# DLRM forward pass with embedding lookup, pairwise dot products and MLP

A Trainium2 kernel in raw Bass, and a series of changes to it. Each change is traced through the code, then its result is given.

Five engine programs process 2048 samples as 8 groups of 256, ordered by explicit semaphores. GpSimd gathers the rows of 18 embedding tables by indirect DMA, and the sync engine loads ids, dense features and weights. The other 8 tables, of 1000 rows each, stay in SBUF as a high and a low F32R part and are read by one-hot matmuls. The tensor engine transposes the gathered rows, ScalarE copies them into `embed_t`, and matmuls into the two banks of `gram_ps` form the pairwise products, which ScalarE and VectorE copy into `units`. These pass through the DRAM buffer `bounce` into a packed layout for the MLP; the tensor, scalar and vector engines all walk the same `STEPS` lists.

## The inputs

The reference program's inputs, by name, type and shape:

~~~text
r_dense_features: float32 [2048, 128]
ids: int32 [2048, 26]
tbl_0: float32 [1000, 128]
tbl_1: float32 [125000, 128]
tbl_2: float32 [12500, 128]
tbl_3: float32 [1250, 128]
tbl_4: float32 [12500, 128]
tbl_5: float32 [1000, 128]
tbl_6: float32 [1250, 128]
tbl_7: float32 [1000, 128]
tbl_8: float32 [1000, 128]
tbl_9: float32 [1000, 128]
tbl_10: float32 [12500, 128]
tbl_11: float32 [1000, 128]
tbl_12: float32 [1250, 128]
tbl_13: float32 [1250, 128]
tbl_14: float32 [1250, 128]
tbl_15: float32 [1000, 128]
tbl_16: float32 [1000, 128]
tbl_17: float32 [12500, 128]
tbl_18: float32 [1250, 128]
tbl_19: float32 [1250, 128]
tbl_20: float32 [1000, 128]
tbl_21: float32 [1000, 128]
tbl_22: float32 [1250, 128]
tbl_23: float32 [1000, 128]
tbl_24: float32 [1250, 128]
tbl_25: float32 [12500, 128]
W_top1: float32 [607, 512]
b_top1: float32 [512]
W_top2: float32 [512, 256]
b_top2: float32 [256]
W_top3: float32 [256, 1]
~~~

## The kernel

This version passes the check below.

~~~python
from contextlib import ExitStack
import numpy as np
import concourse.bass as bass
from concourse import mybir
F32 = mybir.dt.float32
F32R = mybir.dt.float32r
F16 = mybir.dt.float16
I32 = mybir.dt.int32
ALU = mybir.AluOpType
ACT = mybir.ActivationFunctionType
P = 128
TABLES = 26
N = TABLES + 1
B = 2048
HOT_ROWS = 1000
HOT = 8
ROWS = [1000, 125000, 12500, 1250, 12500, 1000, 1250, 1000, 1000, 1000, 12500, 1000, 1250, 1250, 1250, 1000, 1000,
        12500, 1250, 1250, 1000, 1000, 1250, 1000, 1250, 12500]
HOT_TABLES = [f for f in range(TABLES) if ROWS[f] == HOT_ROWS][:HOT]
GATHERED_TABLES = [f for f in range(TABLES) if f not in HOT_TABLES]
GATHERED = len(GATHERED_TABLES)
FEATURES = [0] + [1 + f for f in GATHERED_TABLES + HOT_TABLES]
HOT_FEATURE = 1 + GATHERED
HOT_P = 125
HOT_STEPS = HOT_ROWS // HOT_P
HALF_STEPS = HOT_STEPS // 2
LOOKUPS = 2 * HOT
TILE_COUNT = B // P
GROUP = 256
GROUPS = B // GROUP
TILES = GROUP // P
SLOTS = 2 * TILES
HALF = N // 2
UNITS = HALF + 1
CHUNKS = 3
UNIT_P = UNITS * N // CHUNKS
H1, H2 = 512, 256
H1_CHUNKS, H2_CHUNKS = H1 // P, H2 // P
BLOCK = 4
BLOCK_COLS = BLOCK * N
TILE_BLOCKS = P // BLOCK
GROUP_BLOCKS = GROUP // BLOCK
BANK_BLOCKS = 512 // BLOCK_COLS
ROUND_BLOCKS = BANK_BLOCKS
TILE_ROUNDS = TILE_BLOCKS // ROUND_BLOCKS
ROUNDS = TILES * TILE_ROUNDS
PER_BANK = 4
TILE_BANKS = -(-HOT_FEATURE // PER_BANK)
TRANSPOSE_USES = TILES * TILE_BANKS
MLP_USES = H1_CHUNKS + H2_CHUNKS + 1
STEPS = [
    "B0 G0 H0 Q0 G1 H1 G2 Q1 H2 G3 H3 Q2 G4 H4 S0 Q3 W0 G5 H5 W1 M0 G6 W2 M1 G7 M2 Q4 M3 H6 M4 M5".split(),
    "G0 M6 H7 G1 Q0 H8 G2 H9 Q1 G3 H10 G4 H11 Q2 G5 H12 W3 Q3 G6 H13 W4 H14 G7 Q4 H15".split(),
]
LAST_STEPS = [
    "G0 G1 G2 G3 G4 G5 G6 G7 S0 M0 M1 M2 M3 Q0 M4 Q1 M5 Q2 M6 Q3 Q4".split(),
    "G0 G1 G2 G3 G4 G5 G6 G7".split(),
]
FIRST_STEPS = "H0 H1 H2 Q0 H3 H4 H5 Q1 H6 H7 H8 Q2 H9 H10 H11 Q3 H12 H13 Q4 H14 H15".split()
WIDE = 32
def dlrm_tower(nc, dense, ids, hot_ids, row_numbers, tables, w1_dense, w1_again, w1_units, b1, w2, b2, w3, identity, late_rows, bounce, y):
    ctx = ExitStack()
    with ctx:
        def sb(name, shape, dtype):
            return ctx.enter_context(nc.sbuf_tensor(name, shape, dtype))
        def ps(name, shape):
            return ctx.enter_context(nc.psum_tensor(name, shape, F32))
        def sem(name):
            return ctx.enter_context(nc.semaphore(name))
        identity_sb = sb("identity_sb", [P, P], F32)
        late_sb = sb("late_sb", [P, HALF], I32)
        w1d_sb = sb("w1d_sb", [P, H1], F32)
        w1u_hi = sb("w1u_hi", [UNIT_P, CHUNKS, H1], F32R)
        w1u_lo = sb("w1u_lo", [UNIT_P, CHUNKS, H1], F32R)
        w2_hi = sb("w2_hi", [P, H1_CHUNKS, H2], F32R)
        w2_lo = sb("w2_lo", [P, H1_CHUNKS, H2], F32R)
        w3_sb = sb("w3_sb", [P, H2_CHUNKS], F32)
        b1_sb = sb("b1_sb", [P, H1_CHUNKS], F32)
        b2_sb = sb("b2_sb", [P, H2_CHUNKS], F32)
        ids_sb = sb("ids_sb", [P, SLOTS, TABLES], I32)
        rows = sb("rows", [P, TILES, HOT_FEATURE, P], F32)
        hot_ids_sb = sb("hot_ids_sb", [P, B], F16)
        selector = sb("selector", [P, HOT], F16)
        row_numbers_sb = sb("row_numbers_sb", [HOT_P, HOT_STEPS], F32)
        table_hi = sb("table_hi", [HOT_P, HOT, HOT_STEPS, P], F32R)
        table_lo = sb("table_lo", [HOT_P, HOT, HOT_STEPS, P], F32R)
        one_hot = sb("one_hot", [HOT_P, 2, HALF_STEPS, GROUP], F32R)
        embed_t = sb("embed_t", [P, SLOTS, P, WIDE], F32)
        units = sb("units", [P, 2, UNITS, GROUP_BLOCKS], F32)
        packed_hi = sb("packed_hi", [UNIT_P, CHUNKS, GROUP], F32R)
        packed_lo = sb("packed_lo", [UNIT_P, CHUNKS, GROUP], F32R)
        hidden1_hi = sb("hidden1_hi", [P, H1_CHUNKS, GROUP], F32R)
        hidden1_lo = sb("hidden1_lo", [P, H1_CHUNKS, GROUP], F32R)
        scratch = sb("scratch", [P, 4, GROUP], F32)
        y_sb = sb("y_sb", [P, TILE_COUNT], F32)
        packed_raw = scratch[0:UNIT_P, 0:CHUNKS, :]
        hidden1_raw = scratch[:, 0:2, :]
        hidden2 = scratch[:, 2:4, :]
        y_rows = scratch[0:TILE_COUNT, 0, 0:P]
        raw_tables = []
        for k in range(HOT):
            place = embed_t[0:HOT_P, TILES:SLOTS].rearrange("p t b f -> p (t b f)")
            at = place[:, k * HOT_STEPS * P:(k + 1) * HOT_STEPS * P]
            raw_tables.append(at.rearrange("p (j d) -> p j d", d=P))
        landing = [scratch[:, 0:2, :].rearrange("p c b -> p (c b)"), scratch[:, 2:4, :].rearrange("p c b -> p (c b)"),
                   units[:, 1].rearrange("p k q -> p (k q)")[:, 0:H1]]
        w1a_sb = landing[2]
        transpose_ps = ps("transpose_ps", [P, 2, PER_BANK, P])
        gram_ps = ps("gram_ps", [P, 2, 512])
        hot_ids_ps = ps("hot_ids_ps", [P, 512])
        hot_ps = ps("hot_ps", [P, 512])
        mlp_ps = ps("mlp_ps", [P, 2, 512])
        weights_loaded = sem("weights_loaded")
        pieces_loaded = sem("pieces_loaded")
        const_loaded = sem("const_loaded")
        ids_loaded = [sem(f"ids_loaded{i}") for i in range(SLOTS)]
        gathered = [[sem(f"gathered{i}_{u}") for u in range(TILE_BANKS)] for i in range(TILES)]
        dense_loaded = [sem(f"dense_loaded{i}") for i in range(TILES)]
        raw_loaded = [sem(f"raw_loaded{k}") for k in range(HOT)]
        hi_split = sem("hi_split")
        lo_split = sem("lo_split")
        hot_ids_zeroed = sem("hot_ids_zeroed")
        hot_ids_loaded = sem("hot_ids_loaded")
        selector_ready = sem("selector_ready")
        hot_ids_ready = sem("hot_ids_ready")
        one_hot_ready = sem("one_hot_ready")
        hot_ready = sem("hot_ready")
        hot_copied = sem("hot_copied")
        padding_zeroed = sem("padding_zeroed")
        weights_hi = sem("weights_hi")
        weights_lo = sem("weights_lo")
        w1_summed = sem("w1_summed")
        gathers_begun = sem("gathers_begun")
        rounds_begun = sem("rounds_begun")
        transposed = sem("transposed")
        embed_copied = sem("embed_copied")
        gram_ready = sem("gram_ready")
        late_copied = sem("late_copied")
        early_copied = sem("early_copied")
        units_stored = sem("units_stored")
        units_packed = sem("units_packed")
        units_hi = sem("units_hi")
        units_lo = sem("units_lo")
        hidden1_split = sem("hidden1_split")
        mlp_ready = sem("mlp_ready")
        mlp_copied = sem("mlp_copied")
        y_stored = sem("y_stored")
        pieces = [(landing[c][0:UNIT_P], w1u_hi[:, c, :], w1u_lo[:, c, :]) for c in range(CHUNKS)]
        pieces.append((scratch[:, :, :], w2_hi[:, :, :], w2_lo[:, :, :]))
        def features(u):
            return range(PER_BANK * u, min(HOT_FEATURE, PER_BANK * (u + 1)))
        def gathers(u):
            return [f for f in features(u) if f > 0]
        def gram_slot(i):
            return gram_ps[:, i % 2, 0:BANK_BLOCKS * BLOCK_COLS].rearrange("p (q s m) -> p q s m", s=BLOCK, m=N)
        def unit_slot(buf, s, r, first, last):
            at = units[32 * s:32 * s + 32, buf, first:last, r * ROUND_BLOCKS:(r + 1) * ROUND_BLOCKS]
            return at.rearrange("p k q -> p q k")
        block = ctx.enter_context(nc.Block())
        @block.sync
        def _(sp):
            def load_ids(t, slot):
                sp.dma_start(ids_sb[:, slot, :], ids[bass.ds(t * P, P), :]).then_inc(ids_loaded[slot], 16)
            def load_dense(t, t2):
                sp.dma_start(rows[:, t2, 0, :], dense[bass.ds(t * P, P), :]).then_inc(dense_loaded[t2], 16)
            def load_hot_table(k):
                sp.dma_start(raw_tables[k], tables[HOT_TABLES[k]].rearrange("(p j) d -> p j d", p=HOT_P)).then_inc(
                    raw_loaded[k], 16)
            def pack(g, buf):
                sp.wait_ge(early_copied, ROUNDS * (g + 1))
                for s in range(BLOCK):
                    sp.dma_start(bounce.rearrange("(n k) (s q) -> s n k q", n=N, s=BLOCK)[s],
                                 units[32 * s:32 * s + N, buf, :, :]).then_inc(units_stored, 16)
                sp.wait_ge(units_stored, 16 * BLOCK * (g + 1))
                sp.dma_start(packed_raw, bounce.rearrange("(p c) b -> p c b", c=CHUNKS)).then_inc(units_packed, 16)
            def group(g, buf, loads=(True, True)):
                for t2 in range(TILES):
                    if loads[0]:
                        sp.wait_ge(transposed, TRANSPOSE_USES * g + TILE_BANKS * (t2 + 1))
                        load_dense(TILES * (g + 1) + t2, t2)
                    if loads[1]:
                        load_ids(TILES * (g + 2) + t2, buf * TILES + t2)
                pack(g, buf)
            load_ids(0, 0)
            sp.dma_start(identity_sb[:, :], identity).then_inc(const_loaded, 16)
            sp.dma_start(row_numbers_sb[:, :], row_numbers).then_inc(const_loaded, 16)
            load_hot_table(0)
            load_hot_table(1)
            for slot in range(1, SLOTS):
                load_ids(slot, slot)
            for t2 in range(TILES):
                load_dense(t2, t2)
            sp.dma_start(late_sb[:, :], late_rows).then_inc(const_loaded, 16)
            for k in range(2, HOT):
                load_hot_table(k)
            for c in range(CHUNKS):
                sp.dma_start(pieces[c][0], w1_units.rearrange("(p c) h -> c p h", c=CHUNKS)[c]).then_inc(pieces_loaded, 16)
            sp.dma_start(w1d_sb[:, :], w1_dense).then_inc(weights_loaded, 16)
            sp.dma_start(b1_sb[:, :], b1).then_inc(weights_loaded, 16)
            sp.dma_start(b2_sb[:, :], b2).then_inc(weights_loaded, 16)
            sp.dma_start(w3_sb[:, :], w3).then_inc(weights_loaded, 16)
            sp.wait_ge(weights_lo, CHUNKS)
            sp.dma_start(scratch[:, :, :], w2.rearrange("(c p) h -> p c h", p=P)).then_inc(weights_loaded, 16)
            sp.dma_start(w1a_sb, w1_again).then_inc(weights_loaded, 16)
            with sp.Fori(0, GROUPS // 2 - 1) as i:
                group(2 * i, 0)
                group(2 * i + 1, 1)
            group(GROUPS - 2, 0, loads=(True, False))
            group(GROUPS - 1, 1, loads=(False, False))
            sp.wait_ge(mlp_copied, MLP_USES * GROUPS + 2)
            sp.dma_start(y.rearrange("(t p) c -> t (p c)", p=P), y_rows).then_inc(y_stored, 16)
            sp.wait_ge(y_stored, 16)
        @block.gpsimd
        def _(pool):
            def gather(i, slot, first):
                t2 = slot % TILES
                pool.wait_ge(ids_loaded[slot], 16 * (i + 1))
                if not first:
                    pool.sem_inc(gathers_begun, 1)
                for u in range(TILE_BANKS):
                    if not first:
                        pool.wait_ge(transposed, TILE_BANKS * (SLOTS * i + slot - TILES) + u + 1)
                        pool.sem_inc(gathers_begun, 1)
                    for f in gathers(u):
                        table = GATHERED_TABLES[f - 1]
                        nc.gpsimd.indirect_dma_start(
                            rows[:, t2, f, :], None, tables[table],
                            bass.IndirectOffsetOnAxis(ids_sb[:, slot, table:table + 1], 0)).then_inc(gathered[t2][u], 16)
            pool.wait_ge(hot_ids_zeroed, 1)
            nc.gpsimd.dma_start(hot_ids_sb[0:HOT, :], hot_ids).then_inc(hot_ids_loaded, 16)
            for slot in range(SLOTS):
                gather(0, slot, slot < TILES)
            with pool.Fori(1, TILE_COUNT // SLOTS) as i:
                for slot in range(SLOTS):
                    gather(i, slot, False)
        def next_tile(g, buf, t2):
            return (g, buf, 1) if t2 == 0 else (g + 1, 1 - buf, 0)
        @block.scalar
        def _(act):
            def embed_copy(g, buf, t2, u):
                use = t2 * TILE_BANKS + u
                act.wait_ge(transposed, TRANSPOSE_USES * g + use + 1)
                f = features(u)
                out = embed_t[:, buf * TILES + t2, :, f[0]:f[-1] + 1].rearrange("p b n -> p n b")
                nc.scalar.copy(out, transpose_ps[:, use % 2, 0:len(f), :]).then_inc(embed_copied, 1)
            def mlp_copy(g, buf, m):
                act.wait_ge(mlp_ready, MLP_USES * g + m + 1)
                src = mlp_ps[:, m % 2, 0:GROUP]
                if m < H1_CHUNKS:
                    if m >= 2:
                        act.wait_ge(hidden1_split, H1_CHUNKS * g + m - 1)
                    nc.scalar.activation(hidden1_raw[:, m % 2, :], src, ACT.Relu, bias=b1_sb[:, m:m + 1])
                    nc.scalar.activation(hidden1_hi[:, m, :], src, ACT.Relu, bias=b1_sb[:, m:m + 1]).then_inc(mlp_copied, 1)
                elif m < H1_CHUNKS + H2_CHUNKS:
                    c = m - H1_CHUNKS
                    nc.scalar.activation(hidden2[:, c, :].rearrange("p (q s) -> p s q", s=BLOCK),
                                         src.rearrange("p (s q) -> p s q", s=BLOCK),
                                         ACT.Relu, bias=b2_sb[:, c:c + 1]).then_inc(mlp_copied, 1)
                else:
                    nc.scalar.copy(y_sb[:, bass.ds(g * TILES, TILES)], src[:, 0:TILES]).then_inc(mlp_copied, 1)
            def units_upper(g):
                act.wait_ge(units_packed, 16 * (g + 1))
                nc.scalar.copy(packed_hi[:, :, :], packed_raw).then_inc(units_hi, 1)
            def late_columns(g, buf, r):
                act.wait_ge(gram_ready, ROUNDS * g + r + 1)
                for s in range(BLOCK):
                    last = nc.scalar.copy(unit_slot(buf, s, r, 0, UNITS), gram_slot(r)[32 * s:32 * s + 32, :, s, HALF:N])
                last.then_inc(late_copied, 1)
            def hot_copy(g, k, buf):
                act.wait_ge(hot_ready, LOOKUPS * g + 2 * (k + 1))
                out = embed_t[:, buf * TILES:(buf + 1) * TILES, :, HOT_FEATURE + k]
                nc.scalar.copy(out, hot_ps[:, 0:GROUP].rearrange("p (t b) -> p t b", t=TILES)).then_inc(hot_copied, 1)
            def group(g, buf, steps, mlp_before=True):
                for t2 in range(TILES):
                    for step, n in [(x[0], int(x[1:])) for x in steps[t2]]:
                        if step == "G":
                            late_columns(g, buf, t2 * TILE_ROUNDS + n)
                        elif step == "Q":
                            embed_copy(*next_tile(g, buf, t2), n)
                        elif step == "H" and n % 2 == 1:
                            hot_copy(g + 1, n // 2, 1 - buf)
                        elif step == "S" and mlp_before:
                            units_upper(g - 1)
                        elif step == "M" and mlp_before:
                            mlp_copy(g - 1, 1 - buf, n)
                        elif step == "W" and not mlp_before and n < len(pieces):
                            weights_upper(n)
            act.sem_inc(mlp_copied, 1)
            def split_hi(k):
                act.wait_ge(raw_loaded[k], 16)
                nc.scalar.copy(table_hi[:, k], raw_tables[k]).then_inc(hi_split, 1)
            def weights_upper(n):
                if n < CHUNKS:
                    act.wait_ge(pieces_loaded, 16 * CHUNKS)
                else:
                    act.wait_ge(weights_loaded, 16 * 6)
                loaded, hi, _ = pieces[n]
                nc.scalar.copy(hi, loaded).then_inc(weights_hi, 1)
            split_hi(0)
            for step, n in [(x[0], int(x[1:])) for x in FIRST_STEPS]:
                if step == "H" and n % 2 == 0 and n // 2 + 1 < HOT:
                    split_hi(n // 2 + 1)
                elif step == "H" and n % 2 == 1:
                    hot_copy(0, n // 2, 0)
                elif step == "Q":
                    embed_copy(0, 0, 0, n)
            group(0, 0, STEPS, False)
            with act.Fori(0, GROUPS // 2 - 1) as i:
                group(2 * i + 1, 1, STEPS)
                group(2 * i + 2, 0, STEPS)
            group(GROUPS - 1, 1, LAST_STEPS)
            units_upper(GROUPS - 1)
            for m in range(MLP_USES):
                mlp_copy(GROUPS - 1, 1, m)
            act.wait_ge(mlp_ready, MLP_USES * GROUPS + 1)
            nc.scalar.copy(y_rows, mlp_ps[0:TILE_COUNT, 1, 0:P]).then_inc(mlp_copied, 1)
        @block.vector
        def _(dve):
            def early_columns(g, buf, r):
                dve.wait_ge(late_copied, ROUNDS * g + r + 1)
                dve.sem_inc(rounds_begun, 1)
                for s in range(BLOCK):
                    rows_taken = late_sb[32 * s:32 * s + 32, None, :].to_broadcast([32, BANK_BLOCKS, HALF])
                    last = nc.vector.copy_predicated(unit_slot(buf, s, r, 1, UNITS), rows_taken,
                                                     gram_slot(r)[32 * s:32 * s + 32, :, s, 0:HALF])
                last.then_inc(early_copied, 1)
            def make_one_hot(g, n, first=False):
                k, half = n // 2, n % 2
                if not first:
                    dve.wait_ge(hot_ready, LOOKUPS * g + n - 1)
                if half == 0:
                    dve.wait_ge(hot_ids_ready, HOT * g + k + 1)
                steps = slice(half * HALF_STEPS, (half + 1) * HALF_STEPS)
                ids_over = hot_ids_ps[0:HOT_P, None, 0:GROUP].to_broadcast([HOT_P, HALF_STEPS, GROUP])
                numbers_over = row_numbers_sb[:, steps, None].to_broadcast([HOT_P, HALF_STEPS, GROUP])
                nc.vector.tensor_tensor(one_hot[:, half], ids_over, numbers_over, ALU.is_equal).then_inc(one_hot_ready, 1)
            def lower(whole, hi, lo):
                return nc.vector.tensor_tensor(lo, whole, hi.bitcast(F32), ALU.subtract)
            def split_lo(k):
                dve.wait_ge(hi_split, k + 1)
                lower(raw_tables[k], table_hi[:, k], table_lo[:, k]).then_inc(lo_split, 1)
            def units_lower(g):
                dve.wait_ge(units_hi, g + 1)
                lower(packed_raw, packed_hi[:, :, :], packed_lo[:, :, :]).then_inc(units_lo, 1)
            def hidden1_lower(g, m):
                dve.wait_ge(mlp_copied, MLP_USES * g + m + 2)
                lower(hidden1_raw[:, m % 2, :], hidden1_hi[:, m, :], hidden1_lo[:, m, :]).then_inc(hidden1_split, 1)
            def group(g, buf, steps, mlp_before=True):
                for t2 in range(TILES):
                    for step, n in [(x[0], int(x[1:])) for x in steps[t2]]:
                        if step == "G":
                            early_columns(g, buf, t2 * TILE_ROUNDS + n)
                        elif step == "B":
                            make_one_hot(g + 1, 0)
                        elif step == "H" and n + 1 < LOOKUPS:
                            make_one_hot(g + 1, n + 1)
                        elif step == "S" and mlp_before:
                            units_lower(g - 1)
                        elif step == "M" and mlp_before and n < H1_CHUNKS:
                            hidden1_lower(g - 1, n)
                        elif step == "W" and not mlp_before and n < len(pieces):
                            dve.wait_ge(weights_hi, n + 1)
                            lower(*pieces[n]).then_inc(weights_lo, 1)
                        elif step == "W" and not mlp_before and n == len(pieces):
                            dve.wait_ge(weights_loaded, 16 * 6)
                            nc.vector.tensor_tensor(w1d_sb[:, :], w1d_sb[:, :], w1a_sb, ALU.add).then_inc(w1_summed, 1)
            nc.vector.memset(hot_ids_sb[:, :], 0.0).then_inc(hot_ids_zeroed, 1)
            dve.wait_ge(const_loaded, 16 * 3)
            nc.vector.tensor_copy(selector[:, :], identity_sb[:, 0:HOT]).then_inc(selector_ready, 1)
            make_one_hot(0, 0, first=True)
            split_lo(0)
            for step, n in [(x[0], int(x[1:])) for x in FIRST_STEPS]:
                if step == "H" and n + 1 < LOOKUPS:
                    make_one_hot(0, n + 1, first=n == 0)
                if step == "H" and n % 2 == 0 and n // 2 + 1 < HOT:
                    split_lo(n // 2 + 1)
            dve.wait_ge(lo_split, HOT)
            for slot in range(SLOTS):
                last = nc.vector.memset(embed_t[:, slot, :, N:WIDE], 0.0)
            last.then_inc(padding_zeroed, 1)
            group(0, 0, STEPS, False)
            with dve.Fori(0, GROUPS // 2 - 1) as i:
                group(2 * i + 1, 1, STEPS)
                group(2 * i + 2, 0, STEPS)
            group(GROUPS - 1, 1, LAST_STEPS)
            units_lower(GROUPS - 1)
            for m in range(H1_CHUNKS):
                hidden1_lower(GROUPS - 1, m)
        @block.tensor
        def _(pe):
            def transposes(g, buf, t2, u, first=False):
                use = t2 * TILE_BANKS + u
                if u == 0:
                    pe.wait_ge(dense_loaded[t2], 16 * (g + 1))
                pe.wait_ge(gathered[t2][u], 16 * len(gathers(u)) * (g + 1))
                if not (first and use < 2):
                    pe.wait_ge(embed_copied, TRANSPOSE_USES * g + use - 1)
                for i, f in enumerate(features(u)):
                    last = nc.tensor.transpose(transpose_ps[:, use % 2, i, :], rows[:, t2, f, :], identity_sb[:, :])
                last.then_inc(transposed, 1)
            def broadcast_ids(g, k):
                nc.tensor.matmul(hot_ids_ps[0:HOT_P, 0:GROUP], selector[:, k:k + 1].to_broadcast([P, HOT_P]),
                                 hot_ids_sb[:, bass.ds(g * GROUP, GROUP)],
                                 start=True, stop=True).then_inc(hot_ids_ready, 1)
            def look_up(g, n, first=False):
                k, half = n // 2, n % 2
                pe.wait_ge(one_hot_ready, LOOKUPS * g + n + 1)
                if half == 1 and k + 1 < HOT:
                    broadcast_ids(g, k + 1)
                if half == 0 and first:
                    pe.wait_ge(lo_split, k + 1)
                if half == 0 and not (first and k == 0):
                    pe.wait_ge(hot_copied, HOT * g + k)
                for j in range(HALF_STEPS):
                    step = half * HALF_STEPS + j
                    for table in (table_hi, table_lo):
                        last = nc.tensor.matmul(hot_ps[:, 0:GROUP], table[:, k, step, :], one_hot[:, half, j, :],
                                                start=(step == 0 and table is table_hi),
                                                stop=(step == HOT_STEPS - 1 and table is table_lo))
                last.then_inc(hot_ready, 1)
            def gram(g, buf, t2, n, first):
                r = t2 * TILE_ROUNDS + n
                if n == 0:
                    done = (t2 + 1) * TILE_BANKS
                    pe.wait_ge(embed_copied, TRANSPOSE_USES * g + done)
                    pe.wait_ge(hot_copied, HOT * (g + 1))
                if not (first and r < 2):
                    pe.wait_ge(early_copied, ROUNDS * g + r - 1)
                slot = buf * TILES + t2
                for i in range(ROUND_BLOCKS):
                    b = n * ROUND_BLOCKS + i
                    last = nc.tensor.matmul(gram_ps[:, r % 2, i * BLOCK_COLS:(i + 1) * BLOCK_COLS],
                                            embed_t[:, slot, b * BLOCK:(b + 1) * BLOCK, :],
                                            embed_t[:, slot, b * BLOCK:(b + 1) * BLOCK, 0:N],
                                            start=True, stop=True)
                last.then_inc(gram_ready, 1)
            def dense_columns(buf):
                whole = embed_t[:, buf * TILES:(buf + 1) * TILES, :, 0]
                return whole.rearrange("p t (q s) -> p s t q", s=BLOCK)
            def three_products(out, w, x, start, stop):
                nc.tensor.matmul(out, w[0], x[0], start=start, stop=False)
                nc.tensor.matmul(out, w[0], x[1], start=False, stop=False)
                return nc.tensor.matmul(out, w[1], x[0], start=False, stop=stop)
            def mlp(g, buf, m):
                out = mlp_ps[:, m % 2, 0:GROUP]
                need = H1_CHUNKS + H2_CHUNKS if m == H1_CHUNKS + H2_CHUNKS else max(m - 1, 0)
                pe.wait_ge(mlp_copied, MLP_USES * g + need + 1)
                if m < H1_CHUNKS:
                    h = slice(m * P, (m + 1) * P)
                    nc.tensor.matmul(out, w1d_sb[:, h], dense_columns(buf), start=True, stop=False)
                    if m == 0:
                        pe.wait_ge(units_lo, g + 1)
                    for c in range(CHUNKS):
                        last = three_products(out, (w1u_hi[:, c, h], w1u_lo[:, c, h]),
                                              (packed_hi[:, c, :], packed_lo[:, c, :]), False, c == CHUNKS - 1)
                elif m < H1_CHUNKS + H2_CHUNKS:
                    if m == H1_CHUNKS:
                        pe.wait_ge(hidden1_split, H1_CHUNKS * (g + 1))
                    h = slice((m - H1_CHUNKS) * P, (m - H1_CHUNKS + 1) * P)
                    for c in range(H1_CHUNKS):
                        last = three_products(out, (w2_hi[:, c, h], w2_lo[:, c, h]),
                                              (hidden1_hi[:, c, :], hidden1_lo[:, c, :]), c == 0, c == H1_CHUNKS - 1)
                else:
                    for t in range(TILES):
                        for c in range(H2_CHUNKS):
                            last = nc.tensor.matmul(out[:, t:t + 1], hidden2[:, c, t * P:(t + 1) * P], w3_sb[:, c:c + 1],
                                                    start=(c == 0), stop=(c == H2_CHUNKS - 1))
                last.then_inc(mlp_ready, 1)
            def group(g, buf, steps, first=False):
                for t2 in range(TILES):
                    for step, n in [(x[0], int(x[1:])) for x in steps[t2]]:
                        if step == "G":
                            gram(g, buf, t2, n, first)
                        elif step == "Q":
                            transposes(*next_tile(g, buf, t2), n)
                        elif step == "B":
                            broadcast_ids(g + 1, 0)
                        elif step == "H":
                            look_up(g + 1, n)
                        elif step == "M" and not first:
                            mlp(g - 1, 1 - buf, n)
            pe.wait_ge(const_loaded, 16 * 3)
            pe.wait_ge(selector_ready, 1)
            pe.wait_ge(hot_ids_loaded, 16)
            broadcast_ids(0, 0)
            for step, n in [(x[0], int(x[1:])) for x in FIRST_STEPS]:
                if step == "H":
                    look_up(0, n, first=True)
                else:
                    transposes(0, 0, 0, n, first=True)
            pe.wait_ge(padding_zeroed, 1)
            group(0, 0, STEPS, first=True)
            pe.wait_ge(w1_summed, 1)
            pe.wait_ge(weights_loaded, 16 * 6)
            pe.wait_ge(weights_lo, len(pieces))
            with pe.Fori(0, GROUPS // 2 - 1) as i:
                group(2 * i + 1, 1, STEPS)
                group(2 * i + 2, 0, STEPS)
            group(GROUPS - 1, 1, LAST_STEPS)
            for m in range(MLP_USES):
                mlp(GROUPS - 1, 1, m)
            pe.wait_ge(mlp_copied, MLP_USES * GROUPS + 1)
            nc.tensor.transpose(mlp_ps[0:TILE_COUNT, 1, 0:P], y_sb[:, :], identity_sb[:, :]).then_inc(mlp_ready, 1)
def unit_rows():
    def pair(i, j):
        i, j = min(i, j), max(i, j)
        return P + i * N - i * (i + 1) // 2 + (j - i - 1)
    seen, rows = set(), -np.ones((N, UNITS), int)
    for k in range(UNITS):
        for n in range(N):
            m = k - 1 if k and k <= n < k + HALF else HALF + k
            row = pair(FEATURES[n], FEATURES[m]) if n != m else -1
            if row not in seen | {-1}:
                seen.add(row)
                rows[n, k] = row
    assert len(seen) == N * (N - 1) // 2
    return rows.reshape(-1)
def by_partition(x):
    return np.ascontiguousarray(x.reshape(-1, P).T)
def kernel(**inputs):
    import concourse.bacc as bacc
    from concourse.bass_utils import run_bass_kernel_spmd
    a = {name: np.asarray(x) for name, x in inputs.items()}
    pairs = P + N * (N - 1) // 2
    w1 = a["W_top1"]
    where = unit_rows()
    w1_units = np.zeros((UNITS * N, H1), w1.dtype)
    w1_units[where >= 0] = w1[where[where >= 0]]
    late = np.zeros((BLOCK, 32, HALF), np.int32)
    for k in range(1, UNITS):
        late[:, k:k + HALF, k - 1] = 1
    given = {
        "dense": a["r_dense_features"], "ids": a["ids"], "hot_ids": np.ascontiguousarray(a["ids"].T[HOT_TABLES]),
        "row_numbers": np.arange(HOT_ROWS, dtype=np.float32).reshape(HOT_P, HOT_STEPS),
        **{f"table{f}": a[f"tbl_{f}"] for f in range(TABLES)},
        "w1_dense": np.ascontiguousarray(w1[0:P]), "w1_again": np.ascontiguousarray(w1[pairs:]), "w1_units": w1_units,
        "b1": by_partition(a["b_top1"]), "w2": a["W_top2"], "b2": by_partition(a["b_top2"]), "w3": by_partition(a["W_top3"]),
        "identity": np.eye(P, dtype=np.float32), "late_rows": late.reshape(P, HALF),
    }
    nc = bacc.Bacc("TRN2", target_bir_lowering=False, num_devices=1)
    aps = {n: nc.dram_tensor(n, x.shape, mybir.dt.from_np(x.dtype), kind="ExternalInput").ap() for n, x in given.items()}
    y = nc.dram_tensor("y", (B, 1), F32, kind="ExternalOutput").ap()
    bounce = nc.dram_tensor("bounce", (UNITS * N, GROUP), F32, kind="Internal").ap()
    tables = [aps.pop(f"table{f}") for f in range(TABLES)]
    dlrm_tower(nc, tables=tables, bounce=bounce, y=y, **aps)
    result = run_bass_kernel_spmd(nc, [given], core_ids=[0])
    return result.results[0]["y"]
~~~

## The check

Each version is built for the chip and then run in the instruction-level simulator with its race detector on. The run must end, and the outputs must be finite and agree with the reference within bounds. A version can fail by a data race (a PSUM bank conflict among them), a semaphore race, a deadlock, NaN or inf, wrong values, a read of memory that it has not written, or a refusal by the build. The simulator fills memory that was never written with NaN and refuses most reads of bytes that still belong to an earlier tile.

## Change 1, to the kernel above

~~~diff
--- before.py
+++ after.py
@@ -49,7 +49,7 @@
 TRANSPOSE_USES = TILES * TILE_BANKS
 MLP_USES = H1_CHUNKS + H2_CHUNKS + 1
 STEPS = [
-    "B0 G0 H0 Q0 G1 H1 G2 Q1 H2 G3 H3 Q2 G4 H4 S0 Q3 W0 G5 H5 W1 M0 G6 W2 M1 G7 M2 Q4 M3 H6 M4 M5".split(),
+    "B0 G0 Q0 G1 H0 G2 H1 Q1 H2 G3 H3 Q2 G4 H4 S0 Q3 W0 G5 H5 W1 M0 G6 W2 M1 G7 M2 Q4 M3 H6 M4 M5".split(),
     "G0 M6 H7 G1 Q0 H8 G2 H9 Q1 G3 H10 G4 H11 Q2 G5 H12 W3 Q3 G6 H13 W4 H14 G7 Q4 H15".split(),
 ]
 LAST_STEPS = [
~~~

In the first half of `STEPS`, the change moves `H0` behind `Q0` and `G1`, and `H1` behind `G2`, for every engine that walks the list. Two things are to be checked: whether the new order leaves every wait among `look_up`, `hot_copy`, `make_one_hot` and `gram` reachable on each in-order engine, and whether `transposes` and `embed_copy` still alternate safely on `transpose_ps`.

The new half begins `B0 G0 Q0 G1 H0 G2 H1 Q1 H2 G3`, and the G, H and Q steps each keep their ascending order. At Hn, `look_up` n waits for one-hot n, which DVE issued at B0 or H(n-1). DVE's one-hot n+1 at Hn waits for lookups up to n-1; an even one also needs the `broadcast_ids` inside `look_up` n, which itself waits only for one-hot n. `hot_copy` at odd n waits for lookup n of that step. `gram` round r waits for `early_copied` of round r-2, and its `n == 0` waits name copies from earlier half-lists. Every wait points to an earlier step, or to the same step on an engine that does not wait back, so all are reachable.

`transpose_ps` has two banks, picked by `use % 2`. `transposes` waits for `embed_copied` at 10g + use - 1, so the copy of use - 2, the bank's last user, is done; 10 uses per group keep the parity. `embed_copy` waits for `transposed` at 10g + use + 1. `Q0`, now ahead of `H0`, is use 5: it needs 10g + 4 copies, all issued before this half, and its loads wait only on earlier groups.

Verdict: it passes the check.

Result: the version passed the check.

## Change 2, on top of change 1

~~~diff
--- before.py
+++ after.py
@@ -352,8 +352,9 @@
                             early_columns(g, buf, t2 * TILE_ROUNDS + n)
                         elif step == "B":
                             make_one_hot(g + 1, 0)
-                        elif step == "H" and n + 1 < LOOKUPS:
-                            make_one_hot(g + 1, n + 1)
+                            make_one_hot(g + 1, 1)
+                        elif step == "H" and n + 2 < LOOKUPS:
+                            make_one_hot(g + 1, n + 2)
                         elif step == "S" and mlp_before:
                             units_lower(g - 1)
                         elif step == "M" and mlp_before and n < H1_CHUNKS:
@@ -369,11 +370,12 @@
             nc.vector.tensor_copy(selector[:, :], identity_sb[:, 0:HOT]).then_inc(selector_ready, 1)
             make_one_hot(0, 0, first=True)
             split_lo(0)
+            make_one_hot(0, 1, first=True)
             for step, n in [(x[0], int(x[1:])) for x in FIRST_STEPS]:
-                if step == "H" and n + 1 < LOOKUPS:
-                    make_one_hot(0, n + 1, first=n == 0)
                 if step == "H" and n % 2 == 0 and n // 2 + 1 < HOT:
                     split_lo(n // 2 + 1)
+                if step == "H" and n + 2 < LOOKUPS:
+                    make_one_hot(0, n + 2)
             dve.wait_ge(lo_split, HOT)
             for slot in range(SLOTS):
                 last = nc.vector.memset(embed_t[:, slot, :, N:WIDE], 0.0)
@@ -418,6 +420,9 @@
                                                 start=(step == 0 and table is table_hi),
                                                 stop=(step == HOT_STEPS - 1 and table is table_lo))
                 last.then_inc(hot_ready, 1)
+                if half == 0 and k + 1 < HOT:
+                    pe.wait_ge(one_hot_ready, LOOKUPS * g + n + 2)
+                    broadcast_ids(g, k + 1)
             def gram(g, buf, t2, n, first):
                 r = t2 * TILE_ROUNDS + n
                 if n == 0:
~~~

The change makes the vector engine build one-hot halves two lookups ahead and adds to `look_up` a `broadcast_ids` call after the first half of every table but the last. Two things are to be checked: whether each write of `hot_ids_ps` is ordered against every `make_one_hot` read, with `hot_ids_ready` counting one per table, and whether `make_one_hot` overwrites a `one_hot` half only after its lookup has finished.

`hot_ids_ps` fills one 2 KiB PSUM bank. `look_up` keeps its `if half == 1 and k + 1 < HOT:` broadcast and gains another after those first halves, so tables 1 to 7 are written twice. A group raises `hot_ids_ready` by 1 + 7 × 2 = 15, while `make_one_hot` counts `HOT * g + k + 1`, 8 per group.

At the start, `broadcast_ids(0, 0)` makes the count 1, and `look_up(0, 0)` ends with the broadcast of table 1, which makes it 2. `look_up(0, 1)` needs only `one_hot_ready` at 2, already met, and writes table 1 again. DVE's `make_one_hot(0, 2)` waits for `hot_ready` at 1 and `hot_ids_ready` at 2, both met while that second write can be in flight. No line orders the write against the read. The Trainium skill's PSUM page calls a TensorE write beside a VectorE read of one bank and quadrant a collision.

`make_one_hot` n waits for `hot_ready` at 16g + n - 1, so lookup n - 2, the last reader of its `one_hot` half, has finished. That place holds; the data race on `hot_ids_ps` remains.

Verdict: it fails with a data race.

Result: the version failed with a data race.

~~~text
PsumBankConflict: PSUM bank conflict (core 0): DVE READ(hot_ids_ps) and the earlier PE WRITE(hot_ids_ps) both use PSUM bank 4, partitions 0-31, and nothing orders them: the earlier instruction is PE instruction #11 and engine DVE is only synchronized with PE instructions through #10. Two engines may not access one 2048-byte PSUM bank within the same 32-partition quadrant at the same time, reads included and whether or not their bytes overlap (here partitions 0-124 on PE and 0-124 on DVE): the bank is one single-ported RAM per partition and the hardware does not arbitrate. On trn2 the NEFF runs to completion and NRT reports TRAINIUM_NC_ERROR_TYPE_PSUM_COLLISION (NRT_EXEC_COMPLETED_WITH_ERR, code 1004), a colliding read can return corrupted data and a colliding Activation or DVE write is mostly dropped; measured for every pairing of a PE write, an Activation read or write and a DVE read or write in one block, clean across quadrants and across banks. Order the two with a semaphore wait, or put them on different banks. (neuron-cc's scheduler fences such pairs, in a pass concourse does not run; Tile serializes the accesses to each PSUM bank.)
[cut]
~~~

## Change 3, to the kernel above

~~~diff
--- before.py
+++ after.py
@@ -374,7 +374,6 @@
                     make_one_hot(0, n + 1, first=n == 0)
                 if step == "H" and n % 2 == 0 and n // 2 + 1 < HOT:
                     split_lo(n // 2 + 1)
-            dve.wait_ge(lo_split, HOT)
             for slot in range(SLOTS):
                 last = nc.vector.memset(embed_t[:, slot, :, N:WIDE], 0.0)
             last.then_inc(padding_zeroed, 1)
@@ -383,9 +382,6 @@
                 group(2 * i + 1, 1, STEPS)
                 group(2 * i + 2, 0, STEPS)
             group(GROUPS - 1, 1, LAST_STEPS)
-            units_lower(GROUPS - 1)
-            for m in range(H1_CHUNKS):
-                hidden1_lower(GROUPS - 1, m)
         @block.tensor
         def _(pe):
             def transposes(g, buf, t2, u, first=False):
~~~

The change removes the vector engine's wait on `lo_split` before the padding memsets and its `units_lower` and `hidden1_lower` calls after the last group. Two things are to be checked: whether the memsets of `embed_t` are ordered after the `split_lo` reads of `raw_tables`, and whether `units_lo` and `hidden1_split` reach the counts that `mlp(GROUPS - 1, 1, m)` waits for.

`raw_tables` lies in slots 2 and 3 of `embed_t`, 1024 elements per table, so tables 4 to 7 occupy slot 3. DVE issues `split_lo(7)` at H12 of `FIRST_STEPS`, then one-hots 14 and 15, then the four memsets. One-hot 15 waits for `hot_ready` at 14, which covers lookups 0 to 13. Lookup 12 waited for `lo_split` at 7, so `split_lo(0)` to `split_lo(6)` are known to be finished. Only lookup 14 waits for `lo_split` at 8, and DVE waits for no later lookup before the memsets.

The memset of columns 27 to 31 in slot 3 therefore overwrites bytes of `raw_tables[7]` with no wait on its reader. Program order on DVE alone does not show the race detector that an earlier compute instruction has finished. The VectorE page of the Trainium skill reports that one intervening DVE op cleared the same-engine staleness it measured, and five stand here; the rule broken is the check's.

`units_lower` now runs for groups 0 to 6, so `units_lo` ends at 7 while `mlp(GROUPS - 1, 1, 0)` waits for 8. That hang lies after the last group; the memset race comes before group 0.

Verdict: it fails with a data race.

Result: the version failed with a data race.

~~~text
RaceCondition: Single-core race (core 0)
WRITE(embed_t) without proper synchronization with prior op READ(embed_t) which is DVE instruction #24, but this WRITE is only synchronized with DVE instructions through #23.
Prior Instruction I-1631 : DVE TensorTensor wait:S[hi_split]>=8 out=[dt.float32r@table_lo_set+7168:[[8192, 125], [1, 1024]]] in=[dt.float32@embed_t_set+15360:[[16384, 125], [1, 1024]], dt.float32@table_hi_set+7168:[[8192, 125], [1, 1024]]] op=AluOpType.subtract  update:S[lo_split]++1
Current Instruction I-1640 : DVE Memset out=[dt.float32@embed_t_set+12315:[[16384, 128], [32, 128], [1, 5]]] mode=Const constant=0  update:S[padding_zeroed]++1
~~~
